# A change to a kernel

A Trainium2 kernel in raw Bass. Each change is traced through the code before it is run; then its result is given, and at the end why.

## The inputs

From the reference program:

~~~python
kernel_name = 'mk_decoder_postln_d1_seqx_r8_ef5c97'
~~~

The reference program's inputs, by name, type and shape:

~~~text
x: float32 [32, 128, 128]
ctx_1024: float32 [32, 77, 128]
L0_attn_in_proj_w: float32 [772, 128]
L0_attn_conv_w: float32 [512, 1, 4]
L0_attn_conv_b: float32 [512]
L0_attn_norm_w: float32 [256]
L0_attn_out_proj_w: float32 [128, 256]
L0_attn_dt_bias: float32 [4]
L0_attn_A_log: float32 [4]
L0_attn_D_param: float32 [4]
L0_xattn_Wq: float32 [128, 128]
L0_xattn_bq: float32 [128]
L0_xattn_Wk: float32 [128, 128]
L0_xattn_bk: float32 [128]
L0_xattn_Wv: float32 [128, 128]
L0_xattn_bv: float32 [128]
L0_ffn_keys: float32 [16, 128]
L0_ffn_w1: float32 [16, 512, 128]
L0_ffn_b1: float32 [16, 512]
L0_ffn_w2: float32 [16, 128, 512]
L0_ffn_b2: float32 [16, 128]
L0_ffn_rw: float32 [16, 128]
L0_ffn_rb: float32 [16]
~~~

## The kernel

This version passes the check below. Parts that the changes do not touch are left out, as marked.

~~~python
from contextlib import ExitStack
import numpy as np
import concourse.bass as bass
from concourse import mybir
F32 = mybir.dt.float32
F32R = mybir.dt.float32r
F16 = mybir.dt.float16
BF16 = mybir.dt.bfloat16
I32 = mybir.dt.int32
U32 = mybir.dt.uint32
ALU = mybir.AluOpType
ACT = mybir.ActivationFunctionType
AX_X = mybir.AxisListType.X
PE, ACTE, SPE = mybir.EngineType.PE, mybir.EngineType.Activation, mybir.EngineType.SP
P = 128
SEQS, L, D = 32, 128, 128
TOKENS = SEQS * L
LC = 77
HEADS, HD = 4, 64
INNER = HEADS * HD
CONV = INNER + 2 * P
TAPS = 4
PLAIN, TAPPED = (0, 1), (2, 3)
E, TOPK, FF = 16, 4, 512
NF = FF // P
EPS = 1e-5
GT = 4
GROUPS = SEQS // GT
GTOK = GT * L
PADT = 132
OFF = TAPS - 1
STEP = 256
# ... lines 33 to 46 left out
ROWS_RING, WD_RING, Y_RING, HID_RING = 8, 28, 16, 3
BATCH = 4
BATCH_SEMS = Y_RING // BATCH
PART_BUFS, TOTALS = 4, 3
REGION = TOKENS + STEP
MULTIPLES = TOKENS // P
ROW_W = 130
W_COL, DST_COL = 128, 129
W_SCALE = 64.0
# ... lines 56 to 62 stand in the diff
WORDS = PLANNED // WORD
def decoder_layer(nc, x, xT, ctxT, in_wT, conv_w, conv_wc, conv_b, norm_w, out_wT, dt_bias, a_log, d_param,
                  wq, bq, wk, bk, wv, bv, keysT, w1T, b1T, w2T, b2, rwT, rb, out):
    with ExitStack() as ctx:
        def sb(name, shape, dt=F32):
            return ctx.enter_context(nc.sbuf_tensor(name, shape, dt))
# ... lines 69 to 71 left out
        def sem(name):
            if name not in sems:
                sems[name] = ctx.enter_context(nc.semaphore(name))
            return sems[name]
        def wait(eng, name, count):
            if not (isinstance(count, int) and count <= 0):
                eng.wait_ge(sem(name), count)
        def wait_load(eng, name, g, p):
            if p is None:
                wait(eng, name, 16 * g + 16)
            else:
                wait(eng, name, 8 * (g - p) + 16)
# ... lines 84 to 86 left out
        ident = sb("ident", [P, P])
        ident16 = sb("ident16", [P, P], F16)
        causal = sb("causal", [P, P])
        after = sb("after", [P, P])
# ... lines 91 to 104 left out
        conv_hi = sb("conv_hi", [P, TAPS, CONV], F32R)
        conv_lo = sb("conv_lo", [P, TAPS, CONV], F32R)
        z_hi = sb("z_hi", [P, INNER], F32R)
        z_lo = sb("z_lo", [P, INNER], F32R)
        convb = sb("convb", [P, 4])
        convb_half = sb("convb_half", [P, 4])
        tap_w = sb("tap_w", [P, 4, TAPS])
        tap_half = sb("tap_half", [P, 4, TAPS])
        out_wn = sb("out_wn", [P, 2, D])
        normw = sb("normw", [P, 2])
        dcol = sb("dcol", [P, 2])
        d_diag = sb("d_diag", [P, 2, P])
        dtb = sb("dtb", [P, HEADS])
        alog = sb("alog", [P, HEADS])
        a_exp = sb("a_exp", [P, HEADS])
        wq_s = sb("wq_s", [P, D])
        wk_s = sb("wk_s", [P, D])
        wv_n = sb("wv_n", [P, D])
        bq_s = sb("bq_s", [P, 1])
        bk_s = sb("bk_s", [P, 1])
        bv_n = sb("bv_n", [P, D])
        keys_s = sb("keys_s", [P, E])
        rw_s = sb("rw_s", [P, E])
        rb_s = sb("rb_s", [P, E])
        keys_sq = sb("keys_sq", [P, E])
        route_w = sb("route_w", [P, E])
        route_b = sb("route_b", [P, E])
        w_all = sb("w_all", [P, E, 4 * FF], F16)
        def w_views(w):
            lead = "p e" if len(w.shape) == 3 else "p"
            cut = (lambda a, b: w[:, :, a:b]) if len(w.shape) == 3 else (lambda a, b: w[:, a:b])
            return (cut(0, FF).rearrange(f"{lead} (f m) -> {lead} f m", m=P),
                    cut(FF, 2 * FF).rearrange(f"{lead} (f m) -> {lead} f m", m=P),
                    cut(2 * FF, 4 * FF).rearrange(f"{lead} (f a m) -> {lead} f a m", a=2, m=D))
        w1_hi, w1_lo, w2_16 = w_views(w_all[:, :, :])
        b1_s = sb("b1_s", [P, E, NF])
        b2_16 = sb("b2_16", [P, E, D], F16)
        ARENA = 11430
        arena = sb("arena", [P, ARENA])
        used = {"at": 0}
        def take(*shape):
            n = int(np.prod(shape))
            v = arena[:, used["at"]:used["at"] + n]
            used["at"] += n
            assert used["at"] <= ARENA, used["at"]
            if len(shape) == 2:
                v = v.rearrange("p (a b) -> p a b", b=shape[1])
# ... lines 152 to 168 stand in the diff
        th = [take(GTOK) for _ in range(2)]
        xbc = take(4, GTOK)
        z_gate = take(GT, INNER)
        xdt = take(GT, INNER)
        cb_masked = take(GT, L)
        decay = [take(HEADS, L) for _ in range(2)]
        gatedT = take(GT, 2, P)
        res1 = take(GT, D)
        x1_at = used["at"]
        x1 = [take(GT, D) for _ in range(2)]
        junk = take(INNER)
        kT_s = take(GT, LC)
        used["at"] = 0
# ... lines 182 to 185 left out
        assert used["at"] <= x1_at
        used["at"] = x1_at
# ... lines 188 to 217 left out
        xT_g = [sb(f"xT_g{p}", [P, GT, L]) for p in range(2)]
        x_hi = [sb(f"x_hi{p}", [P, GT, PADT], F32R) for p in range(2)]
        x_lo = [sb(f"x_lo{p}", [P, GT, PADT], F32R) for p in range(2)]
# ... lines 221 to 230 left out
        b2_stage = rows[0][0:1, :, :, :].rearrange("p t k w -> p (t k w)")[:, 0:E * D]
        b2_lo = rows[1][0:1, :, :, :].rearrange("p t k w -> p (t k w)")[:, 0:E * D // 2].bitcast(F16)
# ... lines 233 to 335 left out
        def read_plan(plan, at, n, engine, max_val):
            _, values = nc.values_load_multi_w_load_instructions(
                plan[0:1, bass.ds(at, n)], engines=(engine,), min_val=0, max_val=max_val,
# ... lines 339 to 366 left out
            return sum(p for p, _ in UNITS[:u]), n, PAIRS + sum(q for _, q in UNITS[:u]), k
        def read_unit(j, engine):
            pair, n, single, k = unit_entries(j)
            return of_unit(j, read_experts(pair, n, engine), read_experts(single, k, engine) if k else [])
        def w_half(layer, e, hl):
# ... lines 372 to 382 stand in the diff
            at = read_plan(pad_at, first, E // 2, engine, E * REGION - STEP)
            for e in range(E // 2):
                eng.dma_start(rows_dram[bass.ds(at[e], P), :], pad_rows[:, 0, :]).then_inc(sem("padded"), 16)
        @block.sync
# ... lines 387 to 410 stand in the diff
            load(wq_s[:, :], wq)
            load(wk_s[:, :], wk)
# ... lines 413 to 425 stand in the diff
            def load_ctx(g, p):
                wait(sp, "v_proj", g - 1)
                wait(sp, "k_proj", g - 1)
                sp.dma_start(ctx_s[p][:, :, 0:LC],
                             ctxT[:, bass.ds(GT * g, GT), :]).then_inc(sem(f"ctx_loaded{p}"), 16)
            def load_w(wT, first):
                def run(c, p):
                    for n in range(2):
                        wait(sp, "w_low", 4 * c + first + n - 1)
                        load(w_stage[n][:, :], wT[:, bass.ds(2 * c + n, 1), :].rearrange("d e f -> d (e f)"),
# ... lines 436 to 438 left out
            sp.wait_ge(sem("b2_split"), 2)
            load(b2_16[1:2, :, :].rearrange("p e d -> p (e d)"), b2_lo, "b2_moved")
            group_loop(sp, {"load_x": load_x, "load_w1": load_w(w1T, 0), "load_w2": load_w(w2T, 2), "load_ctx": load_ctx}, LOADS)
            for p in range(2):
                sp.wait_ge(sem(f"rows_sent{p}"), 16 * GT * TOPK * len(range(p, EARLY_GROUPS, 2)) + 16)
            sp.wait_ge(sem("plan"), EARLY_PLANNED)
            def load_block(j, cols, at):
                r, n = j % ROWS_RING, len(range(STEP)[cols])
                halves = rows_dram[bass.ds(at, n), 0:D].bitcast(F16).rearrange("r (a d) -> r a d", a=2)
                sp.dma_start(xgT[r][:, :, cols], halves, transpose=True).then_inc(sem(f"xg_loaded{r}"), 16)
                sp.dma_start(row_wd[j % WD_RING][:, cols.start // P:cols.stop // P, :],
                             rows_dram[bass.ds(at, n), W_COL:ROW_W].rearrange("(i p) w -> p i w", p=P)
                             ).then_inc(sem(f"xg_loaded{r}"), 16)
            def load_unit(first):
# ... lines 453 to 456 left out
                for j in range(first, first + len(rows_at)):
                    if j == ROWS_RING // 2:
                        sp.wait_ge(sem("w_low"), 2 * E)
                    if j >= ROWS_RING:
                        sp.wait_ge(sem("up"), 2 * (j - ROWS_RING) + 2)
                    if j >= WD_RING:
                        sp.wait_ge(parts_sem(j - WD_RING), parts_landed(j - WD_RING))
# ... lines 464 to 467 left out
                    if m < STEPS and two_experts(m):
                        if mixed_no(m) >= STAGED // HALVES:
                            sp.wait_ge(sem("down"), m - sum(UNITS[-1]) + HALVES + 1)
# ... lines 471 to 478 left out
            sp.wait_ge(sem("padded"), 16 * E)
            for p in range(2):
                sp.wait_ge(sem(f"rows_sent{p}"), 16 * GT * TOPK * GROUPS // 2 + 16)
            sp.wait_ge(sem("plan"), N_PLAN)
# ... lines 483 to 485 left out
            sp.wait_ge(sem("counts"), 2)
            for p in range(2):
                sp.wait_ge(sem(f"x2_stored{p}"), 16 * (GROUPS // 2))
# ... lines 489 to 491 left out
            for j in range(STEPS - BATCH * BATCH_SEMS, STEPS, BATCH):
                sp.wait_ge(parts_sem(j), parts_landed(j))
            for f in range(GROUPS):
                if f >= PART_BUFS:
                    sp.wait_ge(sem("sum"), 2 * (f - PART_BUFS + 1))
                sp.dma_start(parts[f % PART_BUFS].rearrange("p t k d -> p (t k d)"), parts_v[f, :, :]
                             ).then_inc(sem(f"parts_loaded{f % PART_BUFS}"), 16)
            for p in range(2):
                sp.wait_ge(sem(f"stored{p}"), 16 * (GROUPS // 2))
        @block.gpsimd
        def _(pool):
            pool.memset(ident[:, :], 0.0).then_inc(sem("const0"), 1)
# ... lines 504 to 510 left out
            pool.memset(b2_16[:, :, :], 0.0).then_inc(c, 1)
# ... lines 512 to 516 left out
            for p in range(2):
                pool.memset(x_hi[p][:, :, :].bitcast(F32), 0.0).then_inc(c, 1)
                pool.memset(x_lo[p][:, :, :].bitcast(F32), 0.0).then_inc(c, 1)
# ... lines 520 to 531 left out
            for m in (ident, ident16):
# ... lines 533 to 535 left out
                               pattern=[[1, P]], channel_multiplier=-1).then_inc(c, 1)
            pool.affine_select(out=after_f, in_=ones[:, :], compare_op=ALU.is_gt, fill=0.0, base=0,
                               pattern=[[-1, P]], channel_multiplier=1).then_inc(c, 1)
            pool.affine_select(out=before_f, in_=ones[:, :], compare_op=ALU.is_gt, fill=0.0, base=0,
                               pattern=[[1, P]], channel_multiplier=-1).then_inc(c, 1)
            pool.affine_select(out=upto[:, :, :], in_=upto[:, :, :], compare_op=ALU.is_ge, fill=0.0, base=0,
# ... lines 542 to 547 stand in the diff
                wait(pool, "dta_g", g + 1)
                wait(pool, "seg", GT * (g - 1) + 2 * h + 2)
                gate()
                col = dta_g[p][:, 1, 2 * HEADS * h:2 * HEADS * (h + 1)]
                pool.affine_select(out=adt[h][:, :, :], in_=col.unsqueeze(2).to_broadcast([P, 2 * HEADS, L]),
                                   compare_op=ALU.is_ge, fill=0.0, base=0,
                                   pattern=[[0, 2 * HEADS], [1, L]], channel_multiplier=-1
                                   ).then_inc(sem("adt"), 1)
            def inv_sqrt(n, src, name_in, count, name_out, done_count):
                wait(pool, name_in, count)
                pool.tensor_tensor(var_e[n][:, :], src, eps4[:, :], ALU.add).then_inc(sem(name_out + "_e"), 1)
                wait(pool, name_out + "_e", done_count)
                pool.tensor_tensor(rstd[n][:, :], var_e[n][:, :], minus_half[:, :], ALU.pow).then_inc(sem(name_out), 1)
            pool.wait_ge(c, N_CONST)
            left_over = rows_dram[E * REGION:E * REGION + STEP, :].rearrange("(i p) w -> p i w", p=P)
            for p in range(2):
                half = slice(p * P // 2, (p + 1) * P // 2)
# ... lines 565 to 573 left out
            def send_rows(c_, p, t):
# ... lines 575 to 577 left out
                wait(pool, "dst", 2 * c_ + 1)
# ... lines 579 to 586 left out
            def send_parts(j):
                pool.wait_ge(sem("y_scaled"), j + 1)
                gate()
                for h in range(HALVES):
                    dst = row_wd[j % WD_RING][:, h, 1:2].bitcast(U32)
                    pool.indirect_dma_start(parts_dram, bass.IndirectOffsetOnAxis(ap=dst, axis=0),
# ... lines 593 to 596 left out
                           "norm_b": norm_b} | {f"send{t}": rows_of(t) for t in range(GT)} | {"parts": lambda j, p: send_parts(j)})
            group_loop(pool, pool_parts, POOL_ORDER)
            last_parts(pool_parts, POOL_LAST)
            for j in range(sum(part == "parts" for part, _ in POOL_LAST), STEPS):
                send_parts(j)
            for f in range(GROUPS):
# ... lines 603 to 629 stand in the diff
                    act.activation(xbc[:, c, :], front[c % 2][:, :], ACT.Identity, bias=convb_half[:, c:c + 1])
                    wait(act, "bc", len(TAPPED) * (g - 1) + TAPPED.index(c + 2) + 1)
                    act.activation(th[c % 2], front[c % 2][:, :], ACT.Tanh, bias=convb_half[:, c:c + 1]
                                   ).then_inc(sem("conv_tanh"), 1)
# ... lines 634 to 641 stand in the diff
                                   scale=tap_half[:, c, TAPS - 1:TAPS]).then_inc(sem("first_tap"), 1)
                return run
            def tap_tanh(c):
                def run(g, p):
                    wait(act, f"taps{c}", (TAPS - 1) * (g + 1))
                    wait(act, "xbc", len(PLAIN) * g + PLAIN.index(c - 2) + 1)
                    act.activation(th[c % 2], xbc[:, c, :], ACT.Tanh).then_inc(sem("tap_tanh"), 1)
                return run
            def z_tanh(h):
                def run(g, p):
                    wait(act, "gatedT_ps", 2 * g)
                    wait(act, "sumsq", GT * g)
                    wait(act, "z_proj", 2 * g + h + 1)
# ... lines 655 to 658 left out
            def decays(t):
                def run(g, p):
                    wait(act, "seg", GT * g + t + 1)
                    wait(act, "y", GT * g + t - 1)
                    act.activation(decay[t % 2], segs[t % 2][:, :].rearrange("p (h l) -> p h l", h=HEADS),
                                   ACT.Exp).then_inc(sem("decay"), 1)
                return run
            def sum_squares(g, p):
                wait(act, "rms", g)
                for t in range(GT):
                    wait(act, "gated", 2 * g + t // 2 + 1)
                    wait(act, "sumsq", GT * g + t)
                    act.activation(junk, z_gate[:, t, :], ACT.Square, scale=INNER ** -0.5,
# ... lines 672 to 684 left out
            def x1_T(b, p):
                wait(act, "x1T_ps", b + 1)
                wait(act, "q_proj", b)
                act.activation(x1T_s[:, :], late[0][:, :], ACT.Copy).then_inc(sem("x1T"), 1)
# ... lines 689 to 692 left out
            def softmax(b, p):
# ... lines 694 to 696 left out
                for t in range(GT):
                    act.activation(prob[:, t, :], late[0][:, t * LC:(t + 1) * LC], ACT.Exp,
                                   bias=neg_max[:, t:t + 1], accum_out=prob_sum[:, t:t + 1]
                                   ).then_inc(sem("prob"), 1)
            def prob_T(b, p):
                wait(act, "probT_ps", b + 1)
                wait(act, "attended", b)
                act.activation(probT[0:LC, :, :], late[1][0:LC, :].rearrange("p (t l) -> p t l", t=GT),
                               ACT.Copy).then_inc(sem("probT"), 1)
            def x2_T(c, p):
                wait(act, "x2T_ps", c + 1)
                wait(act, "logits", c)
                act.activation(x2T_s[:, :], late[0][:, :], ACT.Copy).then_inc(sem("x2T"), 1)
            def row_high(c, p):
                wait(act, "x2", c + 1)
                act.wait_ge(sem(f"rows_sent{p}"), 8 * GT * TOPK * (c - p) + 16)
                act.activation(rows[p][:, :, 0, 0:D // 2].bitcast(F16), x2[p][:, :, :], ACT.Copy
# ... lines 714 to 725 left out
                normalise(0, g, res1, x1[p], "x1")
            def norm1(b, p):
                if not isinstance(b, int) or b >= 2:
                    act.wait_ge(sem(f"x2_stored{p}"), 8 * (b - p))
                wait(act, "x2T_ps", b - 1)
                wait(act, "row_low", b - 1)
# ... lines 732 to 737 stand in the diff
                            "p (f m) -> p f m", m=P), ACT.Copy, scale=W_SCALE).then_inc(sem("w_high"), 1)
                return run
            def top_exp(c, p):
                wait(act, "top_diff", c + 1)
                wait(act, "row_w", c)
                act.activation(e4[:, :, :], d4[:, :, :], ACT.Exp).then_inc(sem("top_exp"), 1)
                wait(act, "row_low", c + 1)
                act.activation(rows[p][:, :, 1:TOPK, 0:D],
                               rows[p][:, :, 0:1, 0:D].to_broadcast([P, GT, TOPK - 1, D]), ACT.Copy
                               ).then_inc(sem("row_copies"), 1)
            def gelus(j, ex):
                p = j % 2
                wait(act, "hid_low", 2 * (j - 1))
                for f in range(NF):
                    act.wait_ge(sem("up"), 2 * j + f // 2 + 1)
                    for n, e in enumerate(ex):
                        width = STEP // len(ex)
                        at = (f % 2) * STEP + n * width
                        ins = act.activation(hid[p][:, f, n * width:(n + 1) * width],
                                             banks[2 * p + f // 2][:, at:at + width], ACT.Gelu,
                                             bias=b1_s[:, bass.ds(e, 1), f:f + 1].rearrange("p e f -> p (e f)"),
                                             scale=1.0 / W_SCALE)
                    ins.then_inc(sem("hidden"), 1)
                    if f == 1:
                        wait(act, "down", j - HID_RING + 1)
                        act.wait_ge(sem("hidden"), NF * j + 2)
                        act.activation(hid16[j % HID_RING][:, 0:2, 0, :], hid[p][:, 0:2, :], ACT.Copy
# ... lines 765 to 774 left out
            act_parts = ({"split_x": split_x, "norm0": norm0, "norm1": norm1, "gate_T_out": gate_T, "x2_T_out": x2_T, "row_high": row_high,
# ... lines 776 to 778 left out
                       | {f"silu{c}": silu(c) for c in PLAIN} | {f"first_tap{c}": first_tap(c) for c in TAPPED}
                       | {f"tap_tanh{c}": tap_tanh(c) for c in TAPPED} | {f"z_tanh{h}": z_tanh(h) for h in range(2)}
# ... lines 781 to 785 left out
            def norm_out(f, p):
                act.wait_ge(sem("neg_mean"), f + 1)
                if not isinstance(f, int) or f >= 2:
# ... lines 789 to 796 left out
            for f in range(GROUPS):
                norm_out(f, f % 2)
        @block.vector
        def _(dve):
            v = nc.vector
# ... lines 802 to 832 stand in the diff
            v.tensor_tensor(dt3[:, 0, :, :], dtv, dtb[:, :].unsqueeze(1).to_broadcast([P, SEQS, HEADS]), ALU.add
                            ).then_inc(sem("dt_done"), 1)
# ... lines 835 to 841 stand in the diff
            dve.wait_ge(sem("dt_done"), 4)
            v.scalar_tensor_tensor(dtw[:, 6, :], dtw[:, 5, :], 0.0, dtw[:, 2, :], ALU.is_equal, ALU.mult
                                   ).then_inc(sem("dt_done"), 1)
            v.tensor_scalar(dtw[:, 7, :], dtw[:, 5, :], 1e-30, None, ALU.max).then_inc(sem("dt_done"), 1)
            dve.wait_ge(sem("dt_done"), 6)
            v.reciprocal(dtw[:, 5, :], dtw[:, 7, :]).then_inc(sem("dt_done"), 1)
            dve.wait_ge(sem("dt_done"), 7)
            v.tensor_tensor(dtw[:, 7, :], dtw[:, 5, :], dtw[:, 2, :], ALU.mult).then_inc(sem("dt_done"), 1)
            dve.wait_ge(sem("dt_done"), 8)
            dve.wait_ge(sem("dt_act"), 3)
            v.tensor_tensor(dtw[:, 5, :], dtw[:, 7, :], dtw[:, 4, :], ALU.mult).then_inc(sem("dt_done"), 1)
            dve.wait_ge(sem("dt_done"), 9)
            v.tensor_tensor(dtw[:, 7, :], dtw[:, 5, :], dtw[:, 6, :], ALU.add).then_inc(sem("dt_done"), 1)
            dve.wait_ge(sem("dt_done"), 10)
# ... lines 856 to 878 stand in the diff
            def silu(c):
                def run(g, p):
                    wait(dve, "conv_tanh", len(PLAIN) * g + PLAIN.index(c) + 1)
                    v.scalar_tensor_tensor(xbc[:, c, :], th[c % 2], 1.0, xbc[:, c, :], ALU.add, ALU.mult
                                           ).then_inc(sem("xbc"), 1)
                return run
            def taps(c):
                def run(g, p):
                    wait(dve, "first_tap", len(TAPPED) * g + TAPPED.index(c) + 1)
                    out_all = xbc[:, c, :].rearrange("p (t l) -> p t l", t=GT)
                    raw = segs[c % 2][:, :].rearrange("p (t l) -> p t l", t=GT)
                    for n, j in enumerate(range(TAPS - 2, -1, -1)):
                        late_by = TAPS - 1 - j
                        wait(dve, f"taps{c}", (TAPS - 1) * g + n)
                        v.scalar_tensor_tensor(out_all[:, :, late_by:L], raw[:, :, 0:L - late_by],
                                               tap_half[:, c, j:j + 1], out_all[:, :, late_by:L], ALU.mult, ALU.add
                                               ).then_inc(sem(f"taps{c}"), 1)
                return run
            def tapped_silu(c):
                def run(g, p):
                    wait(dve, "tap_tanh", len(TAPPED) * g + TAPPED.index(c) + 1)
# ... lines 900 to 909 left out
            def times_dt(g, p):
                if isinstance(g, int) and g == 0:
# ... lines 912 to 1002 left out
            def top_experts(c, p):
# ... lines 1004 to 1021 left out
                v.tensor_tensor(d4[:, :, :], top8[:, :, 0:TOPK], top8[:, :, 0:1].to_broadcast([P, GT, TOPK]),
                                ALU.subtract).then_inc(sem("top_diff"), 1)
            def chosen(c, p):
                wait(dve, "idx8", c + 1)
                v.tensor_copy(idx_f[:, :, :], idx8[:, :, 0:TOPK]).then_inc(sem("choice"), 1)
                wait(dve, "dst", 2 * c)
                v.tensor_scalar(rows[p][:, :, :, DST_COL].bitcast(U32),
                                dst_of[p][:, :].rearrange("p (t k) -> p t k", k=TOPK), 0.0, None, ALU.add
                                ).then_inc(sem("dst"), 1)
                v.tensor_scalar(dst_of[1 - p][:, :], dst_of[p][:, :], float(GTOK * TOPK), None, ALU.add
                                ).then_inc(sem("dst"), 1)
# ... lines 1033 to 1043 left out
            def weights(c, p):
# ... lines 1045 to 1180 left out
            def scaled(j):
# ... lines 1182 to 1229 left out
            def neg_means(f, p):
                dve.wait_ge(sem("mv2"), f + 1)
                dve.wait_ge(sem("rstd2"), f + 1)
                if not isinstance(f, int) or f >= 2:
# ... lines 1234 to 1236 left out
            def summed(f, p):
                sum_parts(f, p)
                if not isinstance(f, int) or f >= 1:
# ... lines 1240 to 1245 left out
        def _(pe):
# ... lines 1247 to 1249 left out
                mm(ps, llo, rhi, start=False, stop=False)
                return mm(ps, lhi, rhi, start=False, stop=stop)
            pe.wait_ge(sem("xT_loaded"), 64)
            pe.wait_ge(sem("in_w_loaded"), 16)
            for n in range(SEQS):
# ... lines 1255 to 1261 stand in the diff
                        wait(pe, "x_hi", g + 1)
                        wait(pe, "x_lo", g + 1)
                    wait(pe, "xdt", 2 * (g - 1) + c % 2 + 1)
                    ps = front[c % 2][:, :]
                    w = slice(c * P, (c + 1) * P)
                    for j in range(TAPS):
                        ins = three(ps, conv_hi[:, j, w], conv_lo[:, j, w], x_hi[p][:, :, j:j + L],
                                    x_lo[p][:, :, j:j + L], start=(j == 0), stop=(j == TAPS - 1))
                    ins.then_inc(sem("conv"), 1)
                return run
            def project(c):
                def run(g, p):
                    wait(pe, "x_hi", g + 1)
                    wait(pe, "x_lo", g + 1)
                    wait(pe, "decay", GT * g - 1 + c % 2)
                    w = slice(c * P, (c + 1) * P)
                    three(segs[c % 2][:, :], conv_hi[:, TAPS - 1, w], conv_lo[:, TAPS - 1, w],
                          x_hi[p][:, :, OFF:OFF + L], x_lo[p][:, :, OFF:OFF + L]).then_inc(sem("proj"), 1)
                return run
            def z_proj(h):
                def run(g, p):
                    wait(pe, "conv_tanh", len(PLAIN) * g + h + 1)
                    for t in (2 * h, 2 * h + 1):
                        ins = three(front[h][:, (t % 2) * INNER:(t % 2 + 1) * INNER],
                                    x_hi[p][:, t, OFF:OFF + L], x_lo[p][:, t, OFF:OFF + L],
                                    z_hi[:, :], z_lo[:, :])
                    ins.then_inc(sem("z_proj"), 1)
                return run
            def turn_x(g, p):
# ... lines 1291 to 1297 stand in the diff
                    for t in (2 * h, 2 * h + 1):
                        for c in range(2):
                            at = (t % 2) * INNER + c * P
                            ins = nc.tensor.transpose(front[h][:, at:at + P], xbc[:, c, t * L:(t + 1) * L],
                                                      ident[:, :])
                    ins.then_inc(sem("x_turned"), 1)
            def segments(t):
                def run(g, p):
                    wait(pe, "adt", 2 * g + t // 2 + 1)
                    wait(pe, "decay", GT * g + t - 1)
                    if t < 2:
                        wait(pe, f"taps{TAPPED[t]}", (TAPS - 1) * (g + 1))
                    hs = slice(HEADS * (t % 2), HEADS * (t % 2 + 1))
                    mm(segs[t % 2][:, :], after[:, :], adt[t // 2][:, hs, :], start=True, stop=True).then_inc(sem("seg"), 1)
                return run
            def pair_products(g, p):
                wait(pe, "bc", len(TAPPED) * (g + 1))
                wait(pe, "gatedT", 2 * g)
                for t in range(GT):
                    ts = slice(t * L, (t + 1) * L)
                    ins = mm(mids[0][:, ts], xbc[:, 2, ts], xbc[:, 3, ts], start=True, stop=True)
                ins.then_inc(sem("cb"), 1)
            def outputs(t):
                def run(g, p):
# ... lines 1322 to 1328 left out
                    for c in range(2):
                        at = (t % 2) * INNER + c * P
                        mm(ps[:, at:at + P], xbc[:, c, t * L:(t + 1) * L], d_diag[:, c, :], start=True, stop=False)
                        for h in (2 * c, 2 * c + 1):
                            at = (t % 2) * INNER + h * HD
# ... lines 1334 to 1337 left out
            def gate_T(h):
                def run(g, p):
                    wait(pe, "gated", 2 * g + h + 1)
                    for t in (2 * h, 2 * h + 1):
                        for c in range(2):
                            at = (t % 2) * INNER + c * P
# ... lines 1344 to 1436 left out
            def up(j, ex):
# ... lines 1438 to 1443 left out
                for f in range(NF):
                    wait(pe, "hidden", NF * (j - 2) + 2 * (f // 2) + 2)
                    for h in range(len(ex)):
                        wh, wl, _ = weights_of(j, ex, h)
                        at = (f % 2) * STEP + h * width
# ... lines 1449 to 1505 left out
def kernel(x, ctx_1024, L0_attn_in_proj_w, L0_attn_conv_w, L0_attn_conv_b, L0_attn_norm_w, L0_attn_out_proj_w,
# ... lines 1507 to 1515 left out
    (xx, cc, inw, cw, cb, nw, ow, dtb, al, dp, wq, bq, wk, bk, wv, bv, keys, w1, b1, w2, b2, rw, rb) = a
    laid = dict(
        x=xx, xT=xx.reshape(TOKENS, D).T, ctxT=cc.transpose(2, 0, 1), in_wT=inw.T,
        conv_w=cw.reshape(CONV, TAPS).T.reshape(-1), conv_wc=cw.reshape(4, P, TAPS).transpose(1, 0, 2), conv_b=cb.reshape(4, P).T, norm_w=nw.reshape(2, P).T,
        out_wT=ow.T.reshape(2, P, D).transpose(1, 0, 2), dt_bias=dtb, a_log=al, d_param=dp,
# ... lines 1521 to 1533 left out
~~~

## The check

Each version is built for the chip and then run in the instruction-level simulator with its race detector on. The run must end, and the outputs must be finite and agree with the reference within bounds. A version can fail by a data race, a semaphore race, a deadlock, NaN or inf, wrong values, a read of memory that it has not written, or a refusal by the build. The simulator fills memory that was never written with NaN and refuses most reads of bytes that still belong to an earlier tile. The race detector takes semaphore waits and drains, with what follows from them, as order. Queue order serves between TensorE's matmuls and transposes, except in the row-tile case below; on another engine it does not order a compute instruction's write after an earlier compute instruction's read, whatever the distance. It also counts as data races, when nothing orders them, two engines on one PSUM bank and 32-partition quadrant, reads included; two matmuls from different row tiles of one tiling mode into one bank and quadrant; and two Pool instructions in which different Q7 cores both read or both write the same 16 partitions, the cores being counted from each operand's start partition. A wait on an engine's compute instruction covers its earlier compute instructions. Most reads of SBUF or PSUM bytes last written under another tensor's name are refused, padding included.

## Change 1, to the kernel above

~~~diff
--- before.py
+++ after.py
@@ -56,7 +56,9 @@
 SKIP_DST = 1 << 20
 NORM_FACT = float(1.0 / np.sqrt(np.float32(D)))
 N_CONST = 26
-N_WEIGHTS = 20
+FIRST_STAGED = 6
+N_WEIGHTS = 18
+PLAIN_W = len(PLAIN) * P
 N_SCALED = 9
 EARLY_PLANNED, PADS_PLANNED, N_PLAN = 18, 21, 57
 WORD = 4
@@ -152,17 +154,25 @@
             if len(shape) == 3:
                 v = v.rearrange("p (a b c) -> p a b c", b=shape[1], c=shape[2])
             return v
-        in_w = take(CONV + INNER + HEADS)
-        conv_wb = take(TAPS, CONV)
-        conv_f = take(TAPS, CONV)
-        z_half = take(INNER)
-        xT_all = take(SEQS, L)
-        dtw = take(8, SEQS * HEADS)
-        after_f = take(P)
-        before_f = take(P)
-        out_w = take(2, D)
-        wv_s = take(D)
-        bv_s = take(D)
+        in_order = w_all[:, FIRST_STAGED:E, :].rearrange("p e w -> p (e w)").bitcast(F32)
+        staged_at_start = {"at": 0}
+        def take_start(*shape):
+            n, at = int(np.prod(shape)), staged_at_start["at"]
+            staged_at_start["at"] += n
+            assert staged_at_start["at"] <= (E - FIRST_STAGED) * 2 * FF
+            v = in_order[:, at:at + n]
+            return v if len(shape) == 1 else v.rearrange("p (a b) -> p a b", b=shape[1])
+        in_w = take_start(CONV + INNER + HEADS)
+        conv_wb = take_start(TAPS, PLAIN_W)
+        conv_f = take_start(TAPS, PLAIN_W)
+        z_half = take_start(INNER)
+        xT_all = take_start(SEQS, L)
+        dtw = take_start(8, SEQS * HEADS)
+        after_f = take_start(P)
+        before_f = take_start(P)
+        out_w = take_start(2, D)
+        wv_s = take_start(D)
+        bv_s = take_start(D)
         used["at"] = 0
         x_tok = [take(GT, D) for _ in range(2)]
         ctx_s = [take(GT, LC + 1) for _ in range(2)]
@@ -372,11 +382,10 @@
             if layer == 0:
                 return (w1_hi, w1_lo)[hl][:, bass.ds(e, 1), :, :].rearrange("p e f m -> p (e f) m")
             return w2_16[:, bass.ds(e, 1), :, hl, :].rearrange("p e f m -> p (e f) m")
-        def arena_free(eng):
+        def staging_free(eng):
             eng.wait_ge(sem("dt_proj"), 1)
-            eng.wait_ge(sem("masks_and_mixer"), 4)
+            eng.wait_ge(sem("masks_and_mixer"), 5)
             eng.wait_ge(sem("dt_done"), 12)
-            eng.wait_ge(sem("masks_and_mixer"), 2)
             eng.wait_ge(sem("scaled"), N_SCALED)
         def pad_experts(eng, engine, first):
             eng.wait_ge(sem("plan"), PADS_PLANNED)
@@ -387,24 +396,15 @@
         def _(sp):
             def load(dst, src, name="weights"):
                 sp.dma_start(dst, src).then_inc(sem(name), 16)
+            load(conv_wb, conv_w.rearrange("(j c) -> j c", j=TAPS)[:, 0:PLAIN_W].partition_broadcast(P), "conv_w_loaded")
             for q in range(4):
                 n = SEQS // 4
                 load(xT_all[:, n * q:n * q + n, :],
                      xT[:, n * L * q:n * L * (q + 1)].rearrange("d (s l) -> d s l", l=L), "xT_loaded")
-            load(conv_wb.rearrange("p j c -> p (j c)"), conv_w.partition_broadcast(P), "conv_w_loaded")
             xT3 = xT.rearrange("d (s l) -> d s l", l=L)
-            load(xT_g[0][:, :, :], xT3[:, 0:GT, :], "xT_loaded0")
-            load(dtb[:, :], dt_bias.partition_broadcast(P))
-            load(alog[:, :], a_log.partition_broadcast(P))
             load(convb[:, :], conv_b)
             load(tap_w[:, :, :], conv_wc)
-            load(out_w, out_wT)
             load(normw[:, :], norm_w)
-            for h in range(HEADS):
-                load(dcol[HD * (h % 2):HD * (h % 2) + HD, h // 2:h // 2 + 1],
-                     d_param[h:h + 1].partition_broadcast(HD))
-            load(wv_s, wv)
-            load(bv_s, bv.partition_broadcast(P))
             load(keys_s[:, :], keysT)
             load(rw_s[:, :], rwT)
             load(rb_s[:, :], rb.partition_broadcast(P))
@@ -413,13 +413,14 @@
             load(bq_s[:, :], bq)
             load(bk_s[:, :], bk)
             load(b1_s[:, :, :], b1T)
+            for h in range(HEADS):
+                load(dcol[HD * (h % 2):HD * (h % 2) + HD, h // 2:h // 2 + 1],
+                     d_param[h:h + 1].partition_broadcast(HD))
             load(b2_stage, b2, "b2_loaded")
             def load_x(g, p):
                 if not isinstance(g, int) or g > 0:
                     wait(sp, "x_lo", g - 1)
                     load(xT_g[p][:, :, :], xT3[:, bass.ds(GT * g, GT), :], f"xT_loaded{p}")
-                if isinstance(g, int) and g <= 1:
-                    arena_free(sp)
                 wait(sp, "res1", GT * (g - 1))
                 sp.dma_start(x_tok[p], x[bass.ds(GT * g, GT), :, :].rearrange("s l d -> l s d")
                              ).then_inc(sem(f"x_loaded{p}"), 16)
@@ -542,6 +543,12 @@
                                pattern=[[1, E], [-1, E]], channel_multiplier=0).then_inc(c, 1)
             pool.iota(pad_rows[:, :, DST_COL:DST_COL + 1].bitcast(I32), [[0, HALVES]], base=SKIP_DST,
                       channel_multiplier=0).then_inc(c, 1)
+            pool.wait_ge(c, N_CONST)
+            pool.wait_ge(sem("b2_loaded"), 16)
+            b2_hi = b2_16[0:1, :, :].rearrange("p e d -> p (e d)")
+            pool.tensor_scalar(b2_hi, b2_stage, W_SCALE, None, ALU.mult).then_inc(sem("b2_split"), 1)
+            pool.wait_ge(sem("b2_split"), 1)
+            pool.scalar_tensor_tensor(b2_lo, b2_stage, W_SCALE, b2_hi, ALU.mult, ALU.subtract).then_inc(sem("b2_split"), 1)
             def gate():
                 pool.sem_inc(sem("gate"), 1)
             def spread_adt(g, p, h):
@@ -603,27 +610,36 @@
                 inv_sqrt(f % TOTALS, mv[f % TOTALS][:, :, 1], "mv2", f + 1, "rstd2", f + 1)
         @block.scalar
         def _(act):
-            act.dma_start(in_w, in_wT).then_inc(sem("in_w_loaded"), 16)
+            def load(dst, src, name="weights"):
+                act.dma_start(dst, src).then_inc(sem(name), 16)
+            load(in_w, in_wT, "in_w_loaded")
+            load(xT_g[0][:, :, :], xT.rearrange("d (s l) -> d s l", l=L)[:, 0:GT, :], "xT_loaded0")
+            load(dtb[:, :], dt_bias.partition_broadcast(P), "dt_w_loaded")
+            load(alog[:, :], a_log.partition_broadcast(P), "dt_w_loaded")
+            load(out_w, out_wT)
+            load(wv_s, wv)
+            load(bv_s, bv.partition_broadcast(P))
             def split_x(g, p):
                 wait_load(act, f"xT_loaded{p}", g, p)
                 wait(act, "z_proj", 2 * (g - 1))
                 wait(act, "x_lo", g - 1)
                 act.activation(x_hi[p][:, :, OFF:OFF + L], xT_g[p][:, :, :], ACT.Copy).then_inc(sem("x_hi"), 1)
+            act.wait_ge(sem("dt_w_loaded"), 32)
+            act.activation(a_exp[:, :], alog[:, :], ACT.Exp).then_inc(sem("dt_act"), 1)
             act.wait_ge(sem("constants"), N_CONST)
-            act.wait_ge(sem("mixer_w"), 2 + len(TAPPED))
-            act.activation(conv_hi[:, :, :], conv_f, ACT.Copy).then_inc(sem("mixer_high"), 1)
             split_x(0, 0)
             act.wait_ge(sem("mixer_w"), 1)
             act.activation(z_hi[:, :], z_half, ACT.Copy).then_inc(sem("mixer_high"), 1)
+            act.activation(conv_hi[:, TAPS - 1, PLAIN_W:CONV], in_w[:, INNER + PLAIN_W:INNER + CONV], ACT.Copy
+                           ).then_inc(sem("mixer_high"), 1)
+            act.wait_ge(sem("mixer_w"), 2)
+            act.activation(conv_hi[:, :, 0:PLAIN_W], conv_f, ACT.Copy).then_inc(sem("mixer_high"), 1)
             act.wait_ge(sem("dt_done"), 2)
             act.activation(dtw[:, 2, :], dtw[:, 1, :], ACT.Exp).then_inc(sem("dt_act"), 1)
-            act.activation(a_exp[:, :], alog[:, :], ACT.Exp).then_inc(sem("dt_act"), 1)
             act.wait_ge(sem("dt_done"), 3)
             act.activation(dtw[:, 4, :], dtw[:, 3, :], ACT.Ln).then_inc(sem("dt_act"), 1)
             def silu(c):
                 def run(g, p):
-                    if isinstance(g, int) and g == 0 and c == PLAIN[0]:
-                        arena_free(act)
                     if c == PLAIN[0]:
                         wait(act, "y", GT * g)
                     wait(act, "conv", len(PLAIN) * g + PLAIN.index(c) + 1)
@@ -634,8 +650,6 @@
                 return run
             def first_tap(c):
                 def run(g, p):
-                    if isinstance(g, int) and g == 0:
-                        arena_free(act)
                     wait(act, "y", GT * g)
                     wait(act, "proj", len(TAPPED) * g + TAPPED.index(c) + 1)
                     act.activation(xbc[:, c, :], segs[c % 2][:, :], ACT.Identity, bias=convb_half[:, c:c + 1],
@@ -732,6 +746,8 @@
                 normalise(1, b, res2, x2[p], "x2")
             def w_high(first):
                 def run(c, p):
+                    if isinstance(c, int) and c == FIRST_STAGED // 2 - 1:
+                        staging_free(act)
                     for n in range(2):
                         act.wait_ge(sem(f"w_loaded{n}"), 16 * (2 * c + first // 2 + 1))
                         act.activation(w_half(first, 2 * c + n, 0), w_stage[n][:, :].rearrange(
@@ -802,31 +818,27 @@
             dve.wait_ge(sem("in_w_loaded"), 16)
             dve.wait_ge(sem("conv_w_loaded"), 16)
             v.tensor_scalar(z_half, in_w[:, 0:INNER], 0.5, None, ALU.mult).then_inc(sem("mixer_w"), 1)
-            v.scalar_tensor_tensor(conv_f, conv_wb, 0.5, in_w[:, INNER:INNER + CONV].unsqueeze(1).to_broadcast(
-                [P, TAPS, CONV]), ALU.mult, ALU.mult).then_inc(sem("mixer_w"), 1)
-            dve.wait_ge(sem("mixer_w"), 2)
-            for c in TAPPED:
-                v.tensor_copy(conv_f[:, TAPS - 1, c * P:(c + 1) * P], in_w[:, INNER + c * P:INNER + (c + 1) * P]
-                              ).then_inc(sem("mixer_w"), 1)
+            v.scalar_tensor_tensor(conv_f, conv_wb, 0.5, in_w[:, INNER:INNER + PLAIN_W].unsqueeze(1).to_broadcast(
+                [P, TAPS, PLAIN_W]), ALU.mult, ALU.mult).then_inc(sem("mixer_w"), 1)
             dve.wait_ge(sem("constants"), N_CONST)
             v.tensor_copy(after[:, :], after_f).then_inc(sem("masks_and_mixer"), 1)
             v.tensor_copy(before16[:, :], before_f).then_inc(sem("masks_and_mixer"), 1)
+            def x_low(g, p):
+                wait(dve, "x_hi", g + 1)
+                wait(dve, "z_proj", 2 * (g - 1))
+                v.tensor_tensor(x_lo[p][:, :, OFF:OFF + L], xT_g[p][:, :, :],
+                                x_hi[p][:, :, OFF:OFF + L].bitcast(F32), ALU.subtract).then_inc(sem("x_lo"), 1)
+            x_low(0, 0)
             dve.wait_ge(sem("mixer_high"), 1)
-            v.tensor_tensor(conv_lo[:, :, :], conv_f, conv_hi[:, :, :].bitcast(F32), ALU.subtract
+            v.tensor_tensor(z_lo[:, :], z_half, z_hi[:, :].bitcast(F32), ALU.subtract).then_inc(sem("masks_and_mixer"), 1)
+            dve.wait_ge(sem("mixer_high"), 2)
+            tapped = slice(PLAIN_W, CONV)
+            v.tensor_tensor(conv_lo[:, TAPS - 1, tapped], in_w[:, INNER + PLAIN_W:INNER + CONV],
+                            conv_hi[:, TAPS - 1, tapped].bitcast(F32), ALU.subtract).then_inc(sem("masks_and_mixer"), 1)
+            dve.wait_ge(sem("mixer_high"), 3)
+            v.tensor_tensor(conv_lo[:, :, 0:PLAIN_W], conv_f, conv_hi[:, :, 0:PLAIN_W].bitcast(F32), ALU.subtract
                             ).then_inc(sem("masks_and_mixer"), 1)
-            dve.wait_ge(sem("mixer_high"), 2)
-            v.tensor_tensor(z_lo[:, :], z_half, z_hi[:, :].bitcast(F32), ALU.subtract).then_inc(sem("masks_and_mixer"), 1)
-            dve.wait_ge(sem("weights"), 16 * N_WEIGHTS)
-            s = sem("scaled")
-            v.tensor_scalar(convb_half[:, :], convb[:, :], 0.5, None, ALU.mult).then_inc(s, 1)
-            v.tensor_scalar(tap_half[:, :, :], tap_w[:, :, :], 0.5, None, ALU.mult).then_inc(s, 1)
-            for c in range(2):
-                v.tensor_scalar(out_wn[:, c, :], out_w[:, c, :], normw[:, c:c + 1], None, ALU.mult).then_inc(s, 1)
-                v.tensor_scalar(d_diag[:, c, :], ident[:, :], dcol[:, c:c + 1], None, ALU.mult).then_inc(s, 1)
-            v.tensor_scalar(wv_n[:, :], wv_s, NORM_FACT, None, ALU.mult).then_inc(s, 1)
-            v.tensor_scalar(bv_n[:, :], bv_s, NORM_FACT, None, ALU.mult).then_inc(s, 1)
-            v.scalar_tensor_tensor(route_w[:, :], keys_s[:, :], 2.0, rw_s[:, :], ALU.mult, ALU.add).then_inc(s, 1)
-            v.tensor_tensor(keys_sq[:, :], keys_s[:, :], keys_s[:, :], ALU.mult).then_inc(sem("keys_sq"), 1)
+            dve.wait_ge(sem("dt_w_loaded"), 32)
             dve.wait_ge(sem("dt_proj"), 1)
             dtv = late[0][:, 0:SEQS * HEADS].rearrange("p (s h) -> p s h", h=HEADS)
             dt3 = dtw.rearrange("p n (s h) -> p n s h", h=HEADS)
@@ -835,7 +847,7 @@
             dve.wait_ge(sem("dt_done"), 1)
             v.scalar_tensor_tensor(dtw[:, 1, :], dtw[:, 0, :], -1.0, dtw[:, 0, :], ALU.mult, ALU.min
                                    ).then_inc(sem("dt_done"), 1)
-            dve.wait_ge(sem("dt_act"), 1)
+            dve.wait_ge(sem("dt_act"), 2)
             v.tensor_scalar(dtw[:, 3, :], dtw[:, 2, :], 1.0, None, ALU.add).then_inc(sem("dt_done"), 1)
             dve.wait_ge(sem("dt_done"), 3)
             v.tensor_scalar(dtw[:, 5, :], dtw[:, 3, :], -1.0, None, ALU.add).then_inc(sem("dt_done"), 1)
@@ -856,23 +868,24 @@
             v.scalar_tensor_tensor(dta[:, 0, :], dtw[:, 0, :], 0.0, dtw[:, 7, :], ALU.max, ALU.add
                                    ).then_inc(sem("dt_done"), 1)
             dve.wait_ge(sem("dt_done"), 11)
-            dve.wait_ge(sem("dt_act"), 2)
             v.scalar_tensor_tensor(dta[:, 1, :].rearrange("p (s h) -> p s h", h=HEADS),
                                    dta[:, 0, :].rearrange("p (s h) -> p s h", h=HEADS), -1.0,
                                    a_exp[:, :].unsqueeze(1).to_broadcast([P, SEQS, HEADS]), ALU.mult, ALU.mult
                                    ).then_inc(sem("dt_done"), 1)
-            dve.wait_ge(sem("b2_loaded"), 16)
-            b2_hi = b2_16[0:1, :, :].rearrange("p e d -> p (e d)")
-            v.tensor_scalar(b2_hi, b2_stage, W_SCALE, None, ALU.mult).then_inc(sem("b2_split"), 1)
-            dve.wait_ge(sem("b2_split"), 1)
-            v.scalar_tensor_tensor(b2_lo, b2_stage, W_SCALE, b2_hi, ALU.mult, ALU.subtract).then_inc(sem("b2_split"), 1)
-            def x_low(g, p):
-                wait(dve, "x_hi", g + 1)
-                wait(dve, "z_proj", 2 * (g - 1))
-                v.tensor_tensor(x_lo[p][:, :, OFF:OFF + L], xT_g[p][:, :, :],
-                                x_hi[p][:, :, OFF:OFF + L].bitcast(F32), ALU.subtract).then_inc(sem("x_lo"), 1)
-            x_low(0, 0)
+            dve.wait_ge(sem("weights"), 16 * N_WEIGHTS)
+            s = sem("scaled")
+            v.tensor_scalar(convb_half[:, :], convb[:, :], 0.5, None, ALU.mult).then_inc(s, 1)
+            v.tensor_scalar(tap_half[:, :, :], tap_w[:, :, :], 0.5, None, ALU.mult).then_inc(s, 1)
+            for c in range(2):
+                v.tensor_scalar(out_wn[:, c, :], out_w[:, c, :], normw[:, c:c + 1], None, ALU.mult).then_inc(s, 1)
+                v.tensor_scalar(d_diag[:, c, :], ident[:, :], dcol[:, c:c + 1], None, ALU.mult).then_inc(s, 1)
+            v.tensor_scalar(wv_n[:, :], wv_s, NORM_FACT, None, ALU.mult).then_inc(s, 1)
+            v.tensor_scalar(bv_n[:, :], bv_s, NORM_FACT, None, ALU.mult).then_inc(s, 1)
+            v.scalar_tensor_tensor(route_w[:, :], keys_s[:, :], 2.0, rw_s[:, :], ALU.mult, ALU.add).then_inc(s, 1)
+            v.tensor_tensor(keys_sq[:, :], keys_s[:, :], keys_s[:, :], ALU.mult).then_inc(sem("keys_sq"), 1)
             def group_dt(g, p):
+                if isinstance(g, int) and g == 0:
+                    dve.wait_ge(sem("dt_done"), 12)
                 wait(dve, "adt", 2 * (g - 1))
                 v.tensor_copy(dta_g[p][:, :, :], dta[:, :, bass.ds(GT * HEADS * g, GT * HEADS)]
                               ).then_inc(sem("dta_g"), 1)
@@ -1255,7 +1268,7 @@
                 ins = mm(late[0][:, HEADS * n:HEADS * (n + 1)], xT_all[:, n, :], in_w[:, INNER + CONV:],
                          start=True, stop=True)
             ins.then_inc(sem("dt_proj"), 1)
-            pe.wait_ge(sem("masks_and_mixer"), 4)
+            pe.wait_ge(sem("masks_and_mixer"), 5)
             def conv(c):
                 def run(g, p):
                     if c == PLAIN[0]:
@@ -1291,7 +1304,7 @@
                 if isinstance(g, int) and g == 0:
                     pe.wait_ge(sem("keys_sq"), 1)
                     mm(late[1][:, 0:E], ones[:, :], keys_sq[:, :], start=True, stop=True).then_inc(sem("keys_norm"), 1)
-                    arena_free(pe)
+                    pe.wait_ge(sem("dt_done"), 1)
                 wait(pe, "xbc", len(PLAIN) * (g + 1))
                 for h in range(2):
                     wait(pe, "z_gate", 2 * g + h + 1)
~~~

### Trace

1. Hunks, in order.
   - Constants: `FIRST_STAGED = 6`, `N_WEIGHTS` 20→18, `PLAIN_W = 256`.
   - Start-up staging (`in_w` to `bv_s`) moves from `arena` to `w_all[:, 6:16, :]`, and `conv_wb`/`conv_f` shrink to 256 columns.
   - `arena_free` becomes `staging_free`, with `masks_and_mixer` at 5.
   - SP: loads are reordered, some move to the scalar queue, and the wait in `load_x` goes.
   - Pool: the b2 split arrives.
   - Act: loads, early `a_exp`, and `conv_hi` in two pieces. The `arena_free` calls leave `silu` and `first_tap`, and `w_high` gains a wait.
   - DVE: `x_low(0, 0)` goes earlier, `conv_lo` is split, the `scaled` block moves after the dt chain, b2 goes, and `group_dt` gains a wait.
   - PE: `masks_and_mixer` at 5, and `arena_free` becomes `dt_done` 1.

2. Does the staging fit? The words are 772 + 1024 + 1024 + 256 + 4096 + 1024 + 128 + 128 + 256 + 128 + 128 = 8964. The view holds 10 × 1024 = 10240 F32 words per partition. It fits, and all of it carries the name `w_all`.

3. Can `w_high` overwrite staging early? Trips 0, 1 and 2 write experts 0 to 5, and trip 3 is the first to reach expert 6. At c = 2 `staging_free(act)` runs if c is a Python int, but the loop's peeling is left out. Its counts are reachable. `masks_and_mixer` has two masks, z_lo, the tapped piece and the plain piece, so 5. `dt_done` reaches 12. `scaled` gets 1+1+4+1+1+1 = 9. The Act readers of staging run earlier and are covered by DVE's `mixer_high` 3 wait. Nothing printed shows a fault here.

4. `weights` count. The old list was dtb, alog, convb, tap_w, out_w, normw, four dcol, wv, bv, keys, rw, rb, wq, wk, bq, bk and b1, which is 20. Without dtb and alog it is 18. Two queues feed the semaphore, but the wait asks for the full 288. `dt_w_loaded` gets 2 × 16 = 32, which both readers ask for.

5. `xT_loaded0` is now raised first by a DMA on Act's queue and later by SP. SP's load for g = 2 waits for `x_lo` 1. That follows `x_hi` 1, which follows the first 16. The increments are ordered.

6. Mixer pieces. Act reads `z_half` after `mixer_w` 1, and DVE had waited for `in_w_loaded` before that, so Act's direct read of `in_w` is ordered too. `conv_f` is read after `mixer_w` 2. Taps 0 to 2 of columns 256:512 of `conv_hi` are no longer written. `conv` uses only c = 0, 1, and `project` reads only tap 3, so no unwritten columns reach a matmul. The values match the old ones, because the old code replaced tap 3 with the unscaled `in_w`.

7. `dt_act` counts: a_exp 1, Exp 2, Ln 3. DVE waits 2 before using `dtw[:, 2, :]` and 3 before `dtw[:, 4, :]`. The first two waits of Act need `dt_done` 2 and 3, which DVE reaches without Act's later work. There is no cycle.

8. b2 on Pool. The memset of `b2_16` precedes through `pool.wait_ge(c, N_CONST)`, and `b2_loaded` covers the source. The second instruction waits for `b2_split` 1, and SP waits for 2. The operands are SBUF, partition 0. Later writers of `rows` depend on later Pool results such as `adt` and the norms, which cover these instructions. The Trainium skill does not say whether Pool takes `scalar_tensor_tensor`, so this stays a small build risk.

9. Removed waits, PE. `turn_x` at g = 0 lost `scaled` 9, and PE reads `d_diag` and `out_wn` later. It still has `pe.wait_ge(sem("keys_sq"), 1)`. That DVE instruction follows all nine `scaled` ones, and a wait on an engine's compute instruction covers its earlier compute instructions. `late[0]` is covered by `dt_done` 1.

10. Removed waits, Act. `silu(0)` at g = 0 was `arena_free(act)`, `y` 0 (skipped), `conv` 1. Now only `conv` 1 remains. The next instruction is `act.activation(xbc[:, c, :], front[c % 2][:, :], ACT.Identity, bias=convb_half[:, c:c + 1])`. Who orders `convb_half`? DVE writes it with `v.tensor_scalar(convb_half[:, :], ...)`, which now comes after `dt_done` 12 and the `weights` 288 wait.

11. Can the `conv` wait carry that order? PE before `conv(0)` has `xT_loaded`, `in_w_loaded`, `masks_and_mixer` 5, `x_hi` 1 and `x_lo` 1; the wait on `xdt` is at a negative count. DVE's `masks_and_mixer` 5 and `x_lo` 1 are both issued before the `scaled` block. Before the loop Act waits for at most `dt_done` 3, also earlier. `keys_sq` is waited for only in `turn_x`, which needs `xbc` 2, so it comes after both silus. `bc` in `silu` is at count ≤ 0 for g = 0, c = 0. Nothing printed orders the write before the read.

12. The same holds for `first_tap`. It reads `convb_half` and `tap_half`, with waits on `y` 0 and `proj` 1. `proj` comes from `project(2)`, which waits for `x_hi`, `x_lo` and a non-positive `decay`. DVE's `taps(2)` reads `tap_half` on DVE itself, after `first_tap` 1, which in the printed lines does not cover the write either. Act's side is open too. Act's group order and lines 765 to 785 are left out, but a wait there for `scaled` would have duplicated the deleted one.

13. Which symptom comes first? DVE's dt chain is a dozen 128-column operations. `conv(0)` is twelve 512-column matmuls, so the write may well land before the read and the values may be right. The detector still sees two engines on the same SBUF bytes with no semaphore path. If the weight loads were late, the read would instead meet unwritten memory.

14. Weighing: space, counts, mixer pieces and PE order hold in the printed lines. The removed `scaled` wait on Act leaves the `convb_half` and `tap_half` reads unordered with DVE's writes on every schedule. The forecast is a data race, with an unwritten read as the less likely form.

Verdict before the run: it fails with a data race (chance of passing: 12 in 100).

### Result

The version was refused by the build.

~~~text
ValueError: I-1893: Engine Pool is invalid for TensorScalarPtr instruction. Must be DVE. A scalar_tensor_tensor runs only on the Vector engine (DVE), and the compiler refuses the program. Use nc.vector.scalar_tensor_tensor
  line 1544, in kernel: decoder_layer(nc, *args, out)
  line 502, in decoder_layer: @block.gpsimd
  line 551, in _: pool.scalar_tensor_tensor(b2_lo, b2_stage, W_SCALE, b2_hi, ALU.mult, ALU.subtract).then_inc(sem("b2_split"), 1)
~~~

## Trying a fix

The build refuses the new `pool.scalar_tensor_tensor(b2_lo, ...)`, because that operation runs only on DVE. Step 8 left it as a small build risk. The change set it off by moving the b2 split from DVE to Pool. The only other printed `scalar_tensor_tensor` calls are on `v`. A repair that keeps the split on Pool needs scaling and subtraction as separate instructions: scale `b2_stage` in place, copy it rounded to `b2_hi`, then subtract. Each step needs a semaphore wait; a separate `b2_scaled` leaves `b2_split` ending at 2, as SP expects. Steps 10 to 12 also hold: `silu` and `first_tap` read `convb_half` and `tap_half`, written in the late `scaled` block, with no printed wait. Waits for `scaled` at group 0 supply that order.

~~~diff
--- before.py
+++ after.py
@@ -547,7 +547,9 @@
             pool.wait_ge(sem("b2_loaded"), 16)
             b2_hi = b2_16[0:1, :, :].rearrange("p e d -> p (e d)")
-            pool.tensor_scalar(b2_hi, b2_stage, W_SCALE, None, ALU.mult).then_inc(sem("b2_split"), 1)
+            pool.tensor_scalar(b2_stage, b2_stage, W_SCALE, None, ALU.mult).then_inc(sem("b2_scaled"), 1)
+            pool.wait_ge(sem("b2_scaled"), 1)
+            pool.tensor_copy(b2_hi, b2_stage).then_inc(sem("b2_split"), 1)
             pool.wait_ge(sem("b2_split"), 1)
-            pool.scalar_tensor_tensor(b2_lo, b2_stage, W_SCALE, b2_hi, ALU.mult, ALU.subtract).then_inc(sem("b2_split"), 1)
+            pool.tensor_tensor(b2_lo, b2_stage, b2_hi, ALU.subtract).then_inc(sem("b2_split"), 1)
             def gate():
                 pool.sem_inc(sem("gate"), 1)
@@ -641,4 +643,6 @@
             def silu(c):
                 def run(g, p):
+                    if isinstance(g, int) and g == 0 and c == PLAIN[0]:
+                        act.wait_ge(sem("scaled"), N_SCALED)
                     if c == PLAIN[0]:
                         wait(act, "y", GT * g)
@@ -652,4 +656,6 @@
                 def run(g, p):
                     wait(act, "y", GT * g)
+                    if isinstance(g, int) and g == 0:
+                        act.wait_ge(sem("scaled"), N_SCALED)
                     wait(act, "proj", len(TAPPED) * g + TAPPED.index(c) + 1)
                     act.activation(xbc[:, c, :], segs[c % 2][:, :], ACT.Identity, bias=convb_half[:, c:c + 1],
~~~

Pool now uses only plain operations, with the same products and rounding, since scaling by 64 is exact. The `scaled` waits close no cycle: DVE needs only `dt_act` 3 from Act, which precedes the loop, and the weight loads. Remaining risks are a build rule on the mixed F32 and F16 subtraction, one more semaphore, and an order removed with `arena_free` that left-out lines needed. These leave a pass likelier than not. Chance of passing: 70 in 100.

The patched version passed the check.

The pass confirms that the build takes the three Pool instructions and that `b2_split` still ends at 2; the patched version was not run on a chip. It cures the refusal and keeps the split on Pool, with one more instruction. The two `scaled` waits were not tested alone, so their need is unproven. The forecast's "only `dt_act` 3" is false: DVE also waits for `x_hi` 1 and `mixer_high` 3, both raised before Act's groups.

## Why change 1 failed

The deciding rule is engine legality: a `scalar_tensor_tensor` is accepted on DVE alone. It comes from the build's message. It is settled before any wait, count or shape matters. Before the change the same computation was issued through `v`, and that choice of engine was its protection.

On a chip. The build refuses this version, so no program exists and nothing reaches a chip.

The trace in hindsight. Step 8 went wrong. It quoted the right instruction, checked its waits and its partition, and then left engine legality as "a small build risk", although a refusal by the build would come before any race. The printed code gave a hint: every other printed `scalar_tensor_tensor` is issued through `v`, while Pool's printed arithmetic before the change is `tensor_tensor`. That is a hint and no proof. Steps 13 and 14 and the verdict therefore named the wrong failure: they forecast a data race, and the build refused the version before any run.

The race forecast in steps 10 to 13 was never run. In the refused version the printed lines leave the `convb_half` write after `dt_done` 12, while Act waits for at most 3 before its groups. The patched version adds `act.wait_ge(sem("scaled"), N_SCALED)` at group 0 in `silu` and `first_tap`, so its pass does not show whether the race was there. Step 14's "on every schedule" was too strong with the group orders of Act and PE left out. Step 11 gives a false reason for setting `keys_sq` aside: in `turn_x` that wait stands before the wait for `xbc`, so it need not come after the silus. What keeps it from helping `silu` is that both `conv` parts must stand before `turn_x` in PE's queue. For `first_tap`, a `project` placed after `turn_x` would carry the order, and the lines that would show this are left out.

Step 3 is also partly false. Act's `Exp` and `Ln` read `dtw`, which is staging too, and come after the instruction that raises `mixer_high` to 3. DVE's waits for `dt_act` 2 and 3, and so `dt_done` 12, cover them.

To carry over. When a change moves an instruction to another engine, settle first whether that engine accepts that exact operation. A `scalar_tensor_tensor` moved from DVE to Pool is refused by the build however well its waits are placed.
